# A change to a kernel

A Trainium2 kernel in Tile for eight cores. Each change is traced through the code before it is run; then its result is given, and at the end why.

## The inputs

From the reference program:

~~~python
kernel_name = 'mk_prb_d1_jaxref_r4_c28868'
~~~

The reference program's inputs, by name, type and shape, before any split over the cores:

~~~text
L0_attn_x: bfloat16 [4, 512, 512]
L0_attn_Wq: bfloat16 [512, 512]
L0_attn_bq: bfloat16 [512]
L0_attn_Wk: bfloat16 [512, 512]
L0_attn_bk: bfloat16 [512]
L0_attn_Wv: bfloat16 [512, 512]
L0_attn_bv: bfloat16 [512]
L0_attn_Wo: bfloat16 [512, 512]
L0_attn_bo: bfloat16 [512]
L0_ffn_gate_cp: bfloat16 [8134]
L0_ffn_up_cp: bfloat16 [8134]
L0_ffn_down_cp: bfloat16 [8134]
~~~

## The kernel

This version passes the check below. Lines that stand in the diff are not repeated here, as marked.

~~~python
import numpy as np
import ml_dtypes
import concourse.bass as bass
from concourse import mybir
from concourse.libnrt import ArmIdentity, get_dma_mask_from_physical
BF = mybir.dt.bfloat16
F32 = mybir.dt.float32
I32 = mybir.dt.int32
AF = mybir.ActivationFunctionType
OP = mybir.AluOpType
ET = mybir.EngineType
AX = mybir.AxisListType
NCTRL = 8134
NB, BQ, NTAP = 52, 20, 6
KR = BQ * NTAP
XW = 1033
PADL = 8
SAFE = 60.0
GROUPS = [list(range(8))]
NARM = 128
KOFF = [0, 512, 896, 1152]
def input_shard_spec():
    return {
        "L0_attn_x": (("core_b", "hbm"), None, None),
        "L0_attn_Wq": (None, "core_a"),
        "L0_attn_Wk": (None, "core_a"),
        "L0_attn_Wv": (None, "core_a"),
        "L0_attn_Wo": ("core_a", None),
        "L0_attn_bq": ("core_a",),
        "L0_attn_bk": ("core_a",),
        "L0_attn_bv": ("core_a",),
    }
def _xq(ql):
    return (ql // 140) * 139 + ql % 140
def _spline_tables():
    n = 2048 * 512
    t = np.linspace(0.0, NCTRL - 1.0, n, dtype=np.float64)
    i = np.clip(np.floor(t).astype(np.int64), 0, NCTRL - 2)
    f = (t - i).astype(np.float32).astype(np.float64)
    f2, f3 = f * f, f * f * f
    co = np.stack([0.5 * (-f + 2 * f2 - f3), 0.5 * (2 - 5 * f2 + 3 * f3),
                   0.5 * (f + 4 * f2 - 3 * f3), 0.5 * (-f2 + f3)])
    idx = np.stack([np.clip(i + k, 0, NCTRL - 1) for k in (-1, 0, 1, 2)])
    nt = np.zeros((8, BQ, NTAP, NB, 128), np.float64)
    base = []
    ql = np.arange(1024)
    x = _xq(ql)
    pp = np.arange(128)
    for c in range(8):
        s = (1024 * c + ql)[:, None] * 128 + pp[None, :]
        ix = idx[:, s] - x[None, :, None]
        lo = int(ix.min())
        assert ix.max() - lo < NTAP, (c, lo, ix.max())
        base.append(lo)
        for k in range(4):
            np.add.at(nt, (c, (ql % BQ)[:, None], ix[k] - lo, (ql // BQ)[:, None], pp[None, :]), co[k][s])
# ... lines 57 to 103 stand in the diff
    wq_d, wk_d, wv_d, wo_d = (ins["L0_attn_W" + s] for s in "qkvo")
    bq_d, bk_d, bv_d, bo_d = (ins["L0_attn_b" + s] for s in "qkvo")
    cps = [ins["L0_ffn_%s_cp" % s] for s in ("gate", "up", "down")]
    out_d = outs[0].rearrange("b s d -> (b s) d")
    nt_np, base = _spline_tables()
# ... lines 109 to 126 stand in the diff
            return psC.tile([128, 512], F32, name=name, tag="C")
        cpad = dr.tile([PADL + 3 * NCTRL + 64], BF, name="cpad")
        def cpd(w):
            return dict(out=cpad[PADL + w * NCTRL:PADL + (w + 1) * NCTRL].rearrange("(a b) -> a b", a=14), in_=cps[w][:].rearrange("(a b) -> a b", a=14))
        warm = sb.tile([128, 512], BF, name="warm")
        nc.vector.memset(warm[:], 0.0)
        x_sb = sb.tile([128, 4, 512], BF, name="x_sb")
        xr = x_d[0].rearrange("(t p) f -> p t f", p=128)
        nc.sync.dma_start(out=x_sb[:, 0:2, :], in_=xr[:, 0:2, :])
        nc.scalar.dma_start(out=x_sb[:, 2:4, :], in_=xr[:, 2:4, :])
        nc.sync.dma_start(**cpd(0))
        nc.scalar.dma_start(**cpd(1))
# ... lines 139 to 151 stand in the diff
            wsb[nm_] = sb.tile([128, 4, 256], BF, name="w" + nm_)
        nc.scalar.dma_start(out=wsb["q"][:], in_=wq_d[:].rearrange("(c p) n -> p c n", p=128))
        bqk = sb.tile([128, 4], BF, name="bqk")
        nc.gpsimd.dma_start(out=bqk[:, 0:2], in_=bq_d[:].rearrange("(g p) -> p g", p=128))
        nc.gpsimd.dma_start(out=bqk[:, 2:4], in_=bk_d[:].rearrange("(g p) -> p g", p=128))
        cpb = sb.tile([KR, 3, XW], BF, name="cpb")
        off = nc.sync.snap((pid * 65066 + 371) // 64)
        for w in range(3):
            srcw = cpad[bass.ds(off + w * NCTRL, XW)]
            srcw = bass.AP(tensor=srcw.tensor, offset=srcw.offset, ap=[[0, BQ], [1, NTAP], [1, XW]])
            nc.sync.dma_start(out=cpb[:, w, :], in_=srcw)
        nt = sb.tile([KR, NB, 128], BF, name="nt")
        def ntload(a, b):
            nc.sync.dma_start(out=nt[:, a:b, :].rearrange("p a b -> p (a b)"),
                              in_=NTD[bass.ds(pid, 1), :, a * 128:b * 128].rearrange("a p f -> (a p) f"))
        ntload(0, 16)
        ntload(16, 32)
        nc.sync.dma_start(out=wsb["k"][:], in_=wk_d[:].rearrange("(c p) n -> p c n", p=128))
# ... lines 170 to 176 stand in the diff
        nc.sync.dma_start(out=bob[:], in_=bo_d[:].unsqueeze(0).to_broadcast([128, 512]))
        wo = sb.tile([128, 2, 512], BF, name="wo")
        nc.sync.dma_start(out=wo[:], in_=wo_d[:].rearrange("(g p) n -> p g n", p=128))
# ... lines 180 to 189 stand in the diff
        mh = sb.tile([128, 4], F32, name="mh")
        nc.gpsimd.memset(mh[:], -0.5)
        warmup(13)
        arms = {a.logical: a for a in (ArmIdentity(k, n=NARM) for k in range(NARM))}
        def mask(a, b):
            return get_dma_mask_from_physical(a.pa.phys, b.pa.phys)
        def bits(m):
            return bin(m).count("1")
        def send(arm, peer, dst, src, sem):
            cc.remote_dma(dst, src, remote_sem=sem, pid=peer.pa.pnc, routing_id=peer.pa.rid, dma_engine_mask=mask(arm, peer))
        st = sb.tile([128, 4, 6], F32, name="st")
        mv = sb.tile([128, 4, 2], F32, name="mv")
        ve = sb.tile([128, 4], F32, name="ve")
        rs = sb.tile([128, 4], F32, name="rs")
        xn = sb.tile([128, 4, 512], BF, name="xn")
        xnT = sb.tile([128, 4, 512], BF, name="xnT")
        sl = [slice(0, 2), slice(2, 4)]
        for t2 in range(2):
            for t in range(2 * t2, 2 * t2 + 2):
                nc.vector.bn_stats(st[:, t, :], x_sb[:, t, :])
            for t in range(2 * t2, 2 * t2 + 2):
                nc.vector.bn_aggr(mv[:, t, :], st[:, t, :])
            nc.vector.tensor_scalar_add(ve[:, sl[t2]], mv[:, sl[t2], 1], 1e-5)
            nc.gpsimd.tensor_tensor(rs[:, sl[t2]], ve[:, sl[t2]], mh[:, sl[t2]], op=OP.pow)
        for t in range(4):
            nc.vector.tensor_scalar(xn[:, t, :], x_sb[:, t, :], mv[:, t, 0:1], rs[:, t:t + 1], op0=OP.subtract, op1=OP.mult)
            tp = psF.tile([128, 4, 128], BF, name="tp", tag="F")
# ... lines 217 to 223 stand in the diff
        qT = sb.tile([128, 2, 512], BF, name="qT")
        kT = sb.tile([128, 2, 512], BF, name="kT")
        v = sb.tile([128, 4, 256], BF, name="v")
        R = sb.tile([KR, NB, 3, BQ], BF, name="R")
# ... lines 228 to 241 stand in the diff
                nc.tensor.matmul(pk[:], lhsT=wsb["k"][:, c, g * 128:(g + 1) * 128], rhs=xnT[:, c, :], start=c == 0, stop=c == 3)
            nc.scalar.activation(kT[:, g, :], pk[:], AF.Identity, bias=bqf[:, 2 + g:3 + g])
        def vv(t2):
            pv = psC.tile([128, 2, 256], F32, name="pv", tag="C")
            for tt in range(2):
                t = t2 * 2 + tt
                for c in range(4):
                    nc.tensor.matmul(pv[:, tt, :], lhsT=xnT[:, c, t * 128:(t + 1) * 128], rhs=wsb["v"][:, c, :], start=c == 0, stop=c == 3)
            nc.vector.tensor_tensor(v[:, t2 * 2:t2 * 2 + 2, :], pv[:], bvb[:].unsqueeze(1).to_broadcast([128, 2, 256]), op=OP.add)
        def masks(w):
            m = rmaskh if w == 2 else rmask
            i0 = cpb[:, w, 0:973].rearrange("p (g x) -> p g x", g=7)
            i0 = bass.AP(tensor=i0.tensor, offset=i0.offset, ap=[list(i0.ap[0]), [139, 7], [20, 7], [1, 20]])
            nc.vector.tensor_tensor(R[:, 0:49, w, :].rearrange("p (g b) q -> p g b q", g=7), i0,
# ... lines 256 to 263 stand in the diff
                if b >= NB:
                    break
                m = min(BQ, nq - b8 * BQ)
                nc.tensor.matmul(ps[:, :, b8 * BQ:b8 * BQ + m], lhsT=nt[:, b, :], rhs=R[:, b, :, 0:m], start=True, stop=True)
            o0, no = bk * 40, nq // 4
            lo = o0
            while lo < o0 + no:
                hi = min(o0 + no, (lo // 128 + 1) * 128)
                nc.scalar.copy(wgu[:, lo // 128, :, :, lo % 128:lo % 128 + hi - lo],
                               ps[:, 0:2, (lo - o0) * 4:(hi - o0) * 4].rearrange("p w (o c) -> p w c o", c=4))
                lo = hi
            nh = nq // 16
            for h in range(2):
                nc.vector.tensor_copy(wd8[:, h, 0, :].rearrange("p (i o) -> p i o", i=8)[:, :, bk * 10:bk * 10 + nh],
# ... lines 278 to 314 stand in the diff
        def av(g, kt):
            n = 512 - kt * 128
            if kt == 0:
                pcl[g] = (bankC("pc"), bankC("pl"))
            pc, pl = pcl[g]
            for h in range(4):
                r = slice(32 * h, 32 * h + 32)
                nc.tensor.matmul(pc[r, kt * 128:512], lhsT=v[:, kt, (g * 4 + h) * 32:(g * 4 + h) * 32 + 32], rhs=P[g][:, h, KOFF[kt]:KOFF[kt] + n],
                                 start=kt == 0, stop=kt == 3)
            for h in range(4):
                r = slice(32 * h, 32 * h + 32)
                nc.tensor.matmul(pl[r, kt * 128:512], lhsT=ones[:, 0:32], rhs=P[g][:, h, KOFF[kt]:KOFF[kt] + n], start=kt == 0, stop=kt == 3)
        later = []
        def drain(n):
            for _ in range(min(n, len(later))):
                later.pop(0)()
        def ctxev(g):
            pc, pl = pcl[g]
            num = sb.tile([128, 512], F32, name="num%d" % g)
            den = sb.tile([128, 512], F32, name="den%d" % g)
# ... lines 335 to 347 stand in the diff
        def norms():
# ... lines 349 to 355 stand in the diff
        def flag(mx):
            pt = bankC("pt")
            nc.tensor.matmul(pt[0:1, 0:128], lhsT=mx[:], rhs=ident, start=True, stop=True)
            row = sb.tile([1, 128], F32, name="row")
            nc.vector.tensor_copy(row[:], pt[0:1, 0:128])
            bnd = sb.tile([1, 1], F32, name="bnd")
            jk = sb.tile([1, 64], F32, name="jk")
            nc.vector.tensor_tensor_reduce(out=jk[:], in0=row[:, 0:64], in1=row[:, 64:128], scale=1.0, scalar=0.0, op0=OP.mult, op1=OP.max, accum_out=bnd[:])
            fl = sb.tile([1, 1], I32, name="fl")
            nc.vector.tensor_scalar(fl[:], bnd[:], SAFE * SAFE, None, op0=OP.is_gt)
            return fl
# ... lines 367 to 386 stand in the diff
        its = {}
        def ffn(i, w):
            if i < 4:
                ks, rhs, dst = range(2 * i, 2 * i + 2), xo[:, :, 0].rearrange("p c a b -> p c (a b)"), it_sb[:, 0, 2 * i:2 * i + 2].rearrange("p k a b -> p k (a b)")
            else:
                q, po = i % 2, (i - 4) // 2
                ks, rhs, dst = range(4 * q, 4 * q + 4), xo[:, :, 1, po], it_sb[:, 1, 4 * q:4 * q + 4, po]
            n = 512 // len(ks)
# ... lines 395 to 401 stand in the diff
                nc.scalar.activation(th[:], pt[:], AF.Tanh, scale=0.5)
                sg = wkp.tile([128, len(ks), n], BF, name="sg")
                nc.vector.scalar_tensor_tensor(sg[:], th[:], 1.0, pt[:], op0=OP.add, op1=OP.mult)
                its[i] = sg
            else:
                nc.vector.tensor_tensor(dst, its[i][:], pt[:], op=OP.mult)
        part = sb.tile([128, 2, 512], BF, name="part")
# ... lines 409 to 440 stand in the diff
        warmup(3)
        for w in range(3):
            masks(w)
        for g in range(2):
            qq(g)
# ... lines 446 to 460 stand in the diff
        ffn(0, 0)
        fl = flag(mx)
        ffn(0, 1)
# ... lines 464 to 516 stand in the diff
~~~

## The check

Each version is built for the chip and then run in the instruction-level simulator with its race detector on. The run must end, and the outputs must be finite and agree with the reference within bounds. A version can fail by a data race, a semaphore race, a deadlock, NaN or inf, wrong values, a read of memory that it has not written, or a refusal by the build. The simulator fills memory that was never written with NaN and refuses most reads of bytes that still belong to an earlier tile. Tile gives a tile its slot at its first write; tiles of one tag take their slots in the order in which the code first writes them, while other ready work may be reordered; a deadlock over slots is found when the kernel is built.

## Change 1, to the kernel above

~~~diff
--- before.py
+++ after.py
@@ -57,47 +57,57 @@
     assert min(base) + PADL >= 0
     assert max(base) + NTAP + XW <= NCTRL + 64
     return nt.reshape(8, KR, NB * 128).astype(ml_dtypes.bfloat16), base
+SLOPE = 2.0 ** (-0.5 * (np.arange(16) + 1))
 def _attn_tables():
-    slope = 2.0 ** (-0.5 * (np.arange(16) + 1))
-    out = np.zeros((8, 128, 56), np.float32)
-    p = np.arange(128)
+    out = np.zeros((8, 128, 40), np.float32)
     for c in range(8):
         half = c // 4
-        cf = 1.0 / 16 if half else 1.0
-        for j in range(8):
-            for kt in range(4):
-                out[c, :, j * 4 + kt] = slope[half * 8 + j] * (kt * 128 + p - 511.0)
         for g in range(2):
-            out[c, :, 32 + g] = (1.0 / np.sqrt(32.0)) / slope[g * 4 + p // 32]
-        for qt in range(4):
-            out[c, :, 36 + qt * 4:40 + qt * 4] = cf * (384 - 128 * qt)
-        out[c, :, 52] = cf
+            for qt in range(4):
+                for h in range(4):
+                    out[c, :, g * 16 + qt * 4 + h] = SLOPE[half * 8 + g * 4 + h] * (384 - 128 * qt)
+        out[c, :, 32] = 1.0 / 16 if half else 1.0
+        for h in range(4):
+            out[c, 32 * h, 36 + h] = 1.0
     return out
+def _bf(a):
+    return np.asarray(a, np.float32).astype(ml_dtypes.bfloat16)
 def _shift_tables():
-    out = np.zeros((8, 128, 512), np.float32)
+    out = np.zeros((8, 128, 2, 512), ml_dtypes.bfloat16)
     q = np.arange(512)
-    r = np.arange(128) % 32
     for c in range(8):
-        cf = 1.0 / 16 if c // 4 else 1.0
-        out[c] = np.where(r[:, None] == 0, -cf * (q[None, :] - 511.0), (q[None, :] % 128) // 4 == r[:, None] - 1)
-    return out.astype(ml_dtypes.bfloat16)
+        for g in range(2):
+            for h in range(4):
+                sl = SLOPE[c // 4 * 8 + g * 4 + h]
+                hi = _bf(sl)
+                lo = _bf(sl - np.float32(hi))
+                o = out[c, 32 * h:32 * h + 32, g]
+                o[0] = _bf(-sl * (q - 511.0))
+                for r in range(1, 16):
+                    o[r] = _bf((q % 128) // 8 == r - 1)
+                o[16] = o[18] = hi
+                o[17] = o[19] = lo
+    return out
+def _aug_tables():
+    out = np.zeros((32, 4, 2, 128), np.float32)
+    k = np.arange(128)
+    out[0] = 1.0
+    for r in range(1, 16):
+        out[r, :, 0, :] = np.where(k >= 8 * r, -30000.0, 0.0)
+    for kt in range(4):
+        out[16:18, kt] = 128.0 * kt - 512.0
+        out[18:20, kt] = k + 1.0
+    return np.tile(_bf(out), (4, 1, 1, 1))
 def _const_tables():
-    out = np.zeros((128, 128 + BQ * 2 + 128 + 256 + 96), np.float32)
+    out = np.zeros((128, 128 + BQ * 2 + 128 + 32), np.float32)
     out[:, 0:128] = np.eye(128)
     for r in range(KR):
         out[r, 128 + r // NTAP] = 1.0
         out[r, 128 + BQ + r // NTAP] = 0.5
     out[:, 168:296] = 1.0
     a = np.arange(128)
-    r = a % 32
-    out[:, 296:424] = np.where(r[:, None] == 0, 1.0, np.where(a[None, :] >= 4 * r[:, None], -30000.0, 0.0))
-    out[:, 424:552] = (a[:, None] // 4 == r[None, :] - 1) & (r[None, :] > 0)
-    m = np.arange(32) % 4
-    own = (a[:, None] // 32 == m[None, :]).astype(np.float32)
-    for g in range(2):
-        out[:, 552 + 32 * g:584 + 32 * g] = own * 2.0 ** -(g * 4.0 + m + 1)
-    out[:, 616:648] = own
-    return out.astype(ml_dtypes.bfloat16)
+    out[:, 296:328] = a[:, None] // 32 == np.arange(32)[None, :] % 4
+    return _bf(out)
 def kernel(tc, ins, outs):
     nc = tc.nc
     x_d = ins["L0_attn_x"]
@@ -109,18 +119,19 @@
     NTD = nc.inline_tensor(nt_np, name="spline_nt")
     ATD = nc.inline_tensor(_attn_tables(), name="attn_tab")
     STD = nc.inline_tensor(_shift_tables(), name="shift_tab")
+    GTD = nc.inline_tensor(_aug_tables(), name="aug_tab")
     CTD = nc.inline_tensor(_const_tables(), name="const_tab")
     for c in range(8):
         assert (c * 65066 + 371) // 64 == base[c] + PADL
     sb = tc.sbuf_pool(name="sb", bufs=1)
-    psA = tc.psum_pool(name="psA", bufs=4)
+    psA = tc.psum_pool(name="psA", bufs=1)
     psF = tc.psum_pool(name="psF", bufs=2)
     psC = tc.psum_pool(name="psC", bufs=2)
     dr = tc.tile_pool(name="dr", bufs=1, space=bass.MemoryType.DRAM)
     wk = tc.sbuf_pool(name="wkp", bufs=3)
     with sb as sb, psA as psA, psF as psF, psC as psC, dr as dr, wk as wkp, tc.manual_schedule():
         def bankA(name):
-            return psA.tile([128, 512], F32, name=name, tag="A")
+            return psA.tile([128, 4, 512], F32, name=name, tag="A")
         def bankF(name):
             return psF.tile([128, 512], F32, name=name, tag="F")
         def bankC(name):
@@ -139,13 +150,12 @@
         nc.gpsimd.dma_start(**cpd(2))
         nc.gpsimd.dma_start(out=cpad[0:PADL].unsqueeze(0), in_=cps[0][0:PADL].unsqueeze(0))
         nc.gpsimd.dma_start(out=cpad[PADL + 3 * NCTRL:PADL + 3 * NCTRL + 64].unsqueeze(0), in_=cps[0][0:64].unsqueeze(0))
-        ct = sb.tile([128, 648], BF, name="ct")
+        ct = sb.tile([128, 328], BF, name="ct")
         nc.sync.dma_start(out=ct[:], in_=CTD[:])
         ident, rmask, rmaskh, ones = ct[:, 0:128], ct[0:KR, 128:148], ct[0:KR, 148:168], ct[:, 168:296]
-        augd, mpat = ct[:, 296:424], ct[:, 424:552]
-        hsq, hsk = [ct[:, 552:584], ct[:, 584:616]], ct[:, 616:648]
+        hsel = ct[:, 296:328]
         pid = nc.sync.partition_id()
-        at = sb.tile([128, 56], F32, name="at")
+        at = sb.tile([128, 40], F32, name="at")
         nc.sync.dma_start(out=at[:], in_=ATD[bass.ds(pid, 1), :, :].rearrange("a p f -> (a p) f"))
         wsb = {}
         for nm_, d in (("q", wq_d), ("k", wk_d), ("v", wv_d)):
@@ -170,7 +180,9 @@
         ntload(32, 52)
         nc.sync.dma_start(out=wsb["v"][:], in_=wv_d[:].rearrange("(c p) n -> p c n", p=128))
         nm = sb.tile([128, 2, 512], BF, name="nm")
-        nc.sync.dma_start(out=nm[:], in_=STD[bass.ds(pid, 1), :, :].rearrange("a p f -> p a f").to_broadcast([128, 2, 512]))
+        nc.sync.dma_start(out=nm[:], in_=STD[bass.ds(pid, 1), :, :, :].rearrange("a p g f -> (a p) g f"))
+        aug = sb.tile([128, 4, 2, 128], BF, name="aug")
+        nc.sync.dma_start(out=aug[:], in_=GTD[:])
         bvb = sb.tile([128, 256], BF, name="bvb")
         nc.gpsimd.dma_start(out=bvb[:], in_=bv_d[:].unsqueeze(0).to_broadcast([128, 256]))
         bob = sb.tile([128, 512], BF, name="bob")
@@ -180,10 +192,10 @@
         pidv = nc.vector.partition_id()
         halfv = pidv // 4
         def warmup(n):
-            wp = bankA("wp")
+            wp = bankC("wp")
             for _ in range(n):
                 nc.tensor.matmul(wp[:], lhsT=warm[:, 0:128], rhs=warm[:], start=True, stop=True)
-        gu = [sb.tile([128, 4, 1024], BF, name="gu%d" % i) for i in range(2)]
+        gu = [sb.tile([128, 2, 2, 4, 128], BF, name="gu%d" % i) for i in range(1, 4)]
         dw = sb.tile([128, 8, 512], BF, name="dw")
         rb = [sb.tile([128, 512], BF, name="rb%d" % i) for i in range(2)]
         ob = [sb.tile([128, 8, n], BF, name="ob%d" % i) for i, n in enumerate((512, 256, 256))]
@@ -217,7 +229,7 @@
             for c in range(4):
                 nc.tensor.transpose(tp[:, c, :], xn[:, t, c * 128:(c + 1) * 128], ident)
             nc.scalar.copy(xnT[:, :, t * 128:(t + 1) * 128], tp[:])
-        cc_cm = tc.collective(replica_groups=GROUPS, shared_outs=[gu[0][:], gu[1][:], dw[:], rb[0][:], rb[1][:]] + [o[:] for o in ob], sems=8)
+        cc_cm = tc.collective(replica_groups=GROUPS, shared_outs=[t[:] for t in gu + [dw] + rb] + [o[:] for o in ob], sems=9)
         cc = cc_cm.__enter__()
         bqf = sb.tile([128, 4], F32, name="bqf")
         nc.vector.tensor_copy(bqf[:], bqk[:])
@@ -228,14 +240,14 @@
         wgu = sb.tile([128, 2, 2, 4, 128], BF, name="wgu")
         wd8 = sb.tile([128, 2, 4, 512], BF, name="wd8")
         M = sb.tile([128, 2, 4, 4], F32, name="M")
-        Mt = sb.tile([128, 2, 4, 4, 32], BF, name="Mt")
+        Mt = sb.tile([128, 4, 4, 32], BF, name="Mt")
         P = [sb.tile([128, 4, 1280], BF, name="P%d" % g) for g in range(2)]
         ctx = sb.tile([128, 2, 2, 2, 128], BF, name="ctx")
         def qq(g):
             pq = bankC("pq")
             for c in range(4):
                 nc.tensor.matmul(pq[:], lhsT=wsb["q"][:, c, g * 128:(g + 1) * 128], rhs=xnT[:, c, :], start=c == 0, stop=c == 3)
-            nc.vector.tensor_scalar(qT[:, g, :], pq[:], bqf[:, g:g + 1], at[:, 32 + g:33 + g], op0=OP.add, op1=OP.mult)
+            nc.vector.tensor_scalar(qT[:, g, :], pq[:], bqf[:, g:g + 1], float(1.0 / np.sqrt(32.0)), op0=OP.add, op1=OP.mult)
         def kk(g):
             pk = bankF("pk")
             for c in range(4):
@@ -256,8 +268,11 @@
                                     m.unsqueeze(1).unsqueeze(1).to_broadcast([KR, 7, 7, BQ]), op=OP.mult)
             nc.vector.tensor_tensor(R[:, 49:52, w, :], cpb[:, w, 973:1033].rearrange("p (b q) -> p b q", b=3),
                                     m.unsqueeze(1).to_broadcast([KR, 3, BQ]), op=OP.mult)
+        spl = {}
         def spline(bk):
-            ps = psA.tile([128, 3, 160], F32, name="ps", tag="A")
+            if bk % 4 == 0:
+                spl[0] = bankA("ps")
+            ps = spl[0][:, bk % 4, 0:480].rearrange("p (w q) -> p w q", w=3)
             nq = 160 if bk < 6 else 64
             for b8 in range(8):
                 b = bk * 8 + b8
@@ -278,37 +293,37 @@
                                       ps[:, 2, 0:nq].rearrange("p (o h i) -> p h i o", h=2, i=8)[:, h])
         def smax(g, qt):
             kw = (qt + 1) * 128
-            s2 = [bankA("s2") for _ in range(4)]
+            s2 = bankA("s2")
             for h in range(4):
                 r = slice(32 * h, 32 * h + 32)
-                nc.tensor.matmul(s2[h][:, 0:kw], lhsT=qT[r, g, qt * 128:qt * 128 + 128], rhs=kT[r, g, 0:kw], start=True, stop=True)
-            for h in range(4):
-                junk = wkp.tile([128, 512], BF, name="junk")
-                nc.vector.tensor_tensor_reduce(out=junk[:, 0:kw], in0=s2[h][:, 0:kw], in1=wt[:, 512 - kw:512], scale=1.0, scalar=-1e30,
-                                               op0=OP.add, op1=OP.max, accum_out=M[:, g, qt, h:h + 1])
+                nc.tensor.matmul(s2[:, h, 0:kw], lhsT=qT[r, g, qt * 128:qt * 128 + 128], rhs=kT[r, g, 0:kw], start=True, stop=True)
+            for h in range(4):
+                full = wkp.tile([128, 512], F32, name="full")
+                nc.vector.scalar_tensor_tensor(full[:, 0:kw], wt[:, 512 - kw:512], float(SLOPE[g * 4 + h]), s2[:, h, 0:kw], op0=OP.mult, op1=OP.add)
+                nc.vector.reduce_max(M[:, g, qt, h:h + 1], full[:, 0:kw], axis=AX.X)
         def nmx(g):
-            nc.vector.tensor_tensor(Mt[:, g, :, :, 0], at[:, 36:52].rearrange("p (a b) -> p a b", a=4), M[:, g], op=OP.subtract)
-            tp = psA.tile([128, 4, 128], BF, name="tpm", tag="A")
+            nc.vector.memset(Mt[:], 0.0)
+            nc.vector.tensor_tensor(Mt[:, :, :, 0], at[:, g * 16:g * 16 + 16].rearrange("p (a b) -> p a b", a=4), M[:, g], op=OP.subtract)
+            tp = psC.tile([128, 4, 128], BF, name="tpm", tag="C")
             for qt in range(4):
-                nc.tensor.transpose(tp[:, qt, :], Mt[:, g, qt].rearrange("p a b -> p (a b)"), ident)
-            nc.vector.tensor_copy(nm[:, g, :], tp[:].rearrange("p a b -> p (a b)"))
+                nc.tensor.transpose(tp[:, qt, :], Mt[:, qt].rearrange("p a b -> p (a b)"), ident)
+            for h in range(4):
+                r = slice(32 * h, 32 * h + 1)
+                nc.vector.tensor_copy(nm[r, g, :], tp[r].rearrange("p a b -> p (a b)"))
         def sexp(g, kt):
             n = 512 - kt * 128
-            s1 = [bankA("s1") for _ in range(4)]
+            s1 = bankA("s1")
             for h in range(4):
                 r = slice(32 * h, 32 * h + 32)
-                nc.tensor.matmul(s1[h][:, 0:n], lhsT=kT[r, g, kt * 128:kt * 128 + 128], rhs=qT[r, g, kt * 128:512], start=True, stop=False)
+                nc.tensor.matmul(s1[:, h, 0:n], lhsT=kT[r, g, kt * 128:kt * 128 + 128], rhs=qT[r, g, kt * 128:512], start=True, stop=False)
             for h in range(4):
                 r = slice(32 * h, 32 * h + 32)
-                nc.tensor.matmul(s1[h][:, 0:128], lhsT=augd[r, :], rhs=nm[r, g, kt * 128:kt * 128 + 128], start=False, stop=kt == 3)
+                nc.tensor.matmul(s1[:, h, 0:128], lhsT=aug[r, kt, 0, :], rhs=nm[r, g, kt * 128:kt * 128 + 128], start=False, stop=kt == 3)
             if kt < 3:
                 for h in range(4):
-                    r = slice(32 * h, 32 * h + 1)
-                    nc.tensor.matmul(s1[h][:, 128:n], lhsT=ones[r, :], rhs=nm[r, g, kt * 128 + 128:512], start=False, stop=True, tile_position=(32 * h, 0))
-            for h in range(4):
-                j = g * 4 + h
-                nc.scalar.activation(P[g][:, h, KOFF[kt]:KOFF[kt] + n], s1[h][:, 0:n], AF.Exp,
-                                     bias=at[:, j * 4 + kt:j * 4 + kt + 1], scale=float(2.0 ** (-0.5 * (j + 1))))
+                    r = slice(32 * h, 32 * h + 32)
+                    nc.tensor.matmul(s1[:, h, 128:n], lhsT=aug[r, kt, 1, :], rhs=nm[r, g, kt * 128 + 128:512], start=False, stop=True)
+            nc.scalar.activation(P[g][:, :, KOFF[kt]:KOFF[kt] + n], s1[:, :, 0:n], AF.Exp)
             dg = P[g][:, :, KOFF[kt]:KOFF[kt] + 128]
             nc.gpsimd.affine_select(dg, dg, pattern=[[0, 4], [1, 128]], compare_op=OP.is_ge, fill=0.0, base=0, channel_multiplier=-1)
         pcl = {}
@@ -335,13 +350,28 @@
             nc.scalar.copy(den[:], pl[:])
             nc.scalar.copy(num[:], pc[:])
             pcl[g] = (num, den)
-        def ctxo(g, t):
-            pc, pl = pcl[g]
-            c = slice(t * 128, (t + 1) * 128)
-            rl = wkp.tile([128, 128], F32, name="rl")
-            nc.vector.reciprocal(rl[:], pl[:, c])
-            po = 1 - halfv if t < 2 else halfv
-            nc.vector.tensor_tensor(ctx[:, g, t % 2, bass.ds(po, 1), :].rearrange("p a b -> p (a b)"), pc[:, c], rl[:], op=OP.mult)
+        def rowsel(g):
+            num, den = pcl[g]
+            lt = bankC("lt")
+            for t in range(4):
+                nc.tensor.matmul(lt[:, 4 * t:4 * t + 4], lhsT=den[:, t * 128:(t + 1) * 128], rhs=at[:, 36:40], start=True, stop=True)
+            rf = sb.tile([128, 16], F32, name="rf%d" % g)
+            rh = sb.tile([128, 2, 16], BF, name="rh%d" % g)
+            nc.vector.reciprocal(rf[:], lt[:, 0:16])
+            nc.vector.tensor_copy(rh[:, 0, :], rf[:])
+            nc.vector.tensor_tensor(rh[:, 1, :], rf[:], rh[:, 0, :], op=OP.subtract)
+            pcl[g] = (num, rh)
+        def ctxo(g):
+            num, rh = pcl[g]
+            bc = bankC("bc")
+            for t in range(4):
+                for p in range(2):
+                    nc.tensor.matmul(bc[:, t * 128:(t + 1) * 128], lhsT=rh[:, p, 4 * t:4 * t + 4].unsqueeze(2).to_broadcast([128, 4, 32]), rhs=ident, start=p == 0, stop=p == 1)
+            for half in range(2):
+                po = halfv if half else 1 - halfv
+                c = slice(half * 256, half * 256 + 256)
+                nc.vector.tensor_tensor(ctx[:, g, :, bass.ds(po, 1), :].rearrange("p s a t -> p s (a t)"), num[:, c].rearrange("p (s t) -> p s t", s=2),
+                                        bc[:, c].rearrange("p (s t) -> p s t", s=2), op=OP.mult)
         sq = sb.tile([128, 2, 2, 512], BF, name="sq")
         def square(w):
             nc.vector.tensor_tensor(sq[:, w], (qT, kT)[w][:], (qT, kT)[w][:], op=OP.mult)
@@ -349,7 +379,7 @@
             pn = bankF("pn")
             for i in range(4):
                 w, g = i // 2, i % 2
-                nc.tensor.matmul(pn[32 * i:32 * i + 32, :], lhsT=hsk if w else hsq[g], rhs=sq[:, w, g, :], start=True, stop=True)
+                nc.tensor.matmul(pn[32 * i:32 * i + 32, :], lhsT=hsel, rhs=sq[:, w, g, :], start=True, stop=True)
             mx = sb.tile([128, 1], BF, name="mx")
             nc.vector.reduce_max(mx[:], pn[:], axis=AX.X)
             return mx
@@ -367,20 +397,26 @@
         def true_max(fl):
             unsafe = nc.values_load(fl[0:1, 0:1], engines=(ET.PE, ET.DVE), min_val=0, max_val=1)
             with tc.If(unsafe == 1, preferred_fallthrough_block=False):
-                nc.vector.tensor_copy(Mt[:].rearrange("p a b c d -> p (a b) (c d)"), mpat.unsqueeze(1).to_broadcast([128, 8, 128]))
                 for g in range(2):
                     for qt in range(4):
                         smax(g, qt)
                     nmx(g)
-        def sendgu(oh):
+        def sendgu():
             for arm in tc.SwitchCoreId([ET.Pool], n=NARM):
-                r = arm.logical % 8
-                tot = 0
-                for i in range(4):
+                for i in range(1, 4):
                     peer = arms[arm.logical ^ i]
-                    send(arm, peer, gu[oh][:, r % 4, :], wgu[:, oh].rearrange("p a b c -> p (a b c)"), cc.sems[oh])
-                    tot += bits(mask(peer, arm))
-                cc.wait_inc(cc.sems[oh], tot, acquire=[gu[oh][:]])
+                    send(arm, peer, gu[i - 1][:], wgu[:], cc.sems[i - 1])
+                for i in range(1, 4):
+                    cc.wait_inc(cc.sems[i - 1], bits(mask(arms[arm.logical ^ i], arm)), acquire=[gu[i - 1][:]])
+        def senddw():
+            v8 = wd8[:].rearrange("p h d (u v f) -> p h d u v f", u=2, v=2)
+            for e in range(2):
+                nc.gpsimd.tensor_copy(v8[:, :, 1, :, e], v8[:, :, 0, :, 1 - e])
+            for d in range(2):
+                for e in range(2):
+                    nc.gpsimd.tensor_copy(v8[:, :, 2 + d, e], v8[:, :, d, 1 - e])
+            inc = cc.remote_dma_broadcast_einops(dw[:], wd8[:].rearrange("p a b f -> p (a b) f"), remote_sem=cc.sems[3], rearrange="R p S f -> S p R f")
+            cc.wait_inc(cc.sems[3], inc, acquire=[dw[:]])
         it_sb = sb.tile([128, 2, 8, 2, 128], BF, name="it_sb")
         xo = sb.tile([128, 4, 2, 2, 128], BF, name="xo")
         xb = sb.tile([128, 2, 512], F32, name="xb")
@@ -395,7 +431,7 @@
             pt = psF.tile([128, len(ks), n], F32, name="pgu", tag="F")
             for j, k in enumerate(ks):
                 for c in range(4):
-                    nc.tensor.matmul(pt[:, j, :], lhsT=gu[k // 4][:, k % 4, (w * 4 + c) * 128:(w * 4 + c + 1) * 128],
+                    nc.tensor.matmul(pt[:, j, :], lhsT=(gu[k // 2 - 1] if k > 1 else wgu)[:, k % 2, w, c, :],
                                      rhs=rhs[:, c], start=c == 0, stop=c == 3)
             if w == 0:
                 th = wkp.tile([128, len(ks), n], F32, name="th")
@@ -409,32 +445,32 @@
         mine = [sb.tile([128, 512], BF, name="mine%d" % i) for i in range(2)]
         accs = {}
         def down(st_, po, lo=0, hi=512):
-            key = (st_, po, lo)
-            acc = accs[key] = bankA("acc")
+            if not accs:
+                accs["all"] = bankA("acc")
+            acc = accs[st_, po, lo] = accs["all"][:, 2 * st_ + po, lo:hi]
             for k in range(8):
-                ic = 2 * (k % 4) + k // 4
-                nc.tensor.matmul(acc[:, 0:hi - lo], lhsT=it_sb[:, st_, k, po, :], rhs=dw[:, lo // 64:hi // 64, ic * 64:(ic + 1) * 64], start=k == 0, stop=False)
+                nc.tensor.matmul(acc, lhsT=it_sb[:, st_, k, po, :], rhs=dw[:, lo // 64:hi // 64, k * 64:(k + 1) * 64], start=k == 0, stop=False)
             for g in range(2):
-                nc.tensor.matmul(acc[:, 0:hi - lo], lhsT=ctx[:, g, st_, po, :], rhs=wo[:, g, lo:hi], start=False, stop=g == 1)
-        def sendpart(st_):
-            nc.scalar.copy(part[:, st_, :], accs[st_, 0, 0][:])
-            for arm in tc.SwitchCoreId([ET.Pool], n=NARM):
-                peer = arms[arm.logical ^ 4]
-                send(arm, peer, rb[st_][:], part[:, st_, :], cc.sems[3 + st_])
-                cc.wait_inc(cc.sems[3 + st_], bits(mask(peer, arm)), acquire=[rb[st_][:]])
+                nc.tensor.matmul(acc, lhsT=ctx[:, g, st_, po, :], rhs=wo[:, g, lo:hi], start=False, stop=g == 1)
+        def pcopy(st_):
+            nc.scalar.copy(part[:, st_, :], accs[st_, 0, 0])
         def addpart(st_):
             nc.vector.tensor_tensor(xb[:, st_, :], xb[:, st_, :], rb[st_][:], op=OP.add)
         def final(st_, lo, hi):
-            nc.vector.tensor_tensor(mine[st_][:, lo:hi], accs[st_, 1, lo][:, 0:hi - lo], xb[:, st_, lo:hi], op=OP.add)
-        def sendout(parts):
+            nc.vector.tensor_tensor(mine[st_][:, lo:hi], accs[st_, 1, lo], xb[:, st_, lo:hi], op=OP.add)
+        def exchange(parts, st_=None):
             for arm in tc.SwitchCoreId([ET.Pool], n=NARM):
                 r = arm.logical % 8
-                root = arms[arm.logical - r]
-                for n, st_, lo, hi in parts:
-                    send(arm, root, ob[n][:, (r % 4) * 2 + r // 4, :], mine[st_][:, lo:hi], cc.sems[5 + n])
+                root, peer = arms[arm.logical - r], arms[arm.logical ^ 4]
+                for n, s_, lo, hi in parts:
+                    send(arm, root, ob[n][:, (r % 4) * 2 + r // 4, :], mine[s_][:, lo:hi], cc.sems[6 + n])
+                if st_ is not None:
+                    send(arm, peer, rb[st_][:], part[:, st_, :], cc.sems[4 + st_])
+                    cc.wait_inc(cc.sems[4 + st_], bits(mask(peer, arm)), acquire=[rb[st_][:]])
                 if r == 0:
-                    for n, st_, lo, hi in parts:
-                        cc.wait_inc(cc.sems[5 + n], sum(bits(mask(arms[arm.logical + k], root)) for k in range(8)), acquire=[ob[n][:]])
+                    for n, s_, lo, hi in parts:
+                        cc.wait_inc(cc.sems[6 + n], sum(bits(mask(arms[arm.logical + k], root)) for k in range(8)), acquire=[ob[n][:]])
+        def store(parts):
             with tc.If(pid == 0):
                 for n, st_, lo, hi in parts:
                     nc.sync.dma_start(out=out_d.rearrange("(r t p) f -> p r t f", r=8, t=2)[:, :, st_, lo:hi], in_=ob[n][:])
@@ -446,15 +482,14 @@
         square(0)
         for bk in range(4):
             spline(bk)
-        sendgu(0)
         for g in range(2):
             kk(g)
         for bk in range(4, 7):
             spline(bk)
+        sendgu()
         square(1)
         for i, src in ((0, 1 - halfv), (1, halfv)):
             nc.vector.tensor_copy(xo[:, :, :, i, :], xnT[:, :, bass.ds(src * 256, 256)].rearrange("p c (s t) -> p c s t", s=2))
-        sendgu(1)
         vv(0)
         mx = norms()
         vv(1)
@@ -464,53 +499,62 @@
         wt = sb.tile([128, 512], F32, name="wt")
         nc.gpsimd.iota(wt[:], pattern=[[1, 512]], base=-511, channel_multiplier=0, allow_small_or_imprecise_dtypes=True)
         nc.gpsimd.affine_select(wt[:, 384:512], wt[:, 384:512], pattern=[[-1, 128]], compare_op=OP.is_ge, fill=-3e7, base=0, channel_multiplier=1)
-        nc.gpsimd.tensor_scalar(wt[:], wt[:], at[:, 52:53], None, op0=OP.mult)
+        nc.gpsimd.tensor_scalar(wt[:], wt[:], at[:, 32:33], None, op0=OP.mult)
         true_max(fl)
-        def dwork(h):
-            nc.vector.tensor_copy(wd8[:, h, 1:4, :], wd8[:, h, 0, :].unsqueeze(1).to_broadcast([128, 3, 512]))
-        later.extend([lambda: dwork(0), lambda: dwork(1)])
-        steps = [(g, kt) for g in range(2) for kt in range(4)]
-        for i in range(1, 5):
-            a = 2 * i - 2
-            sexp(*steps[a])
-            ffn(i, 0)
-            drain(1)
-            if a:
-                av(*steps[a - 1])
-            if i == 3:
-                ctxev(0)
-                later.extend([lambda t=t: ctxo(0, t) for t in range(4)])
-            sexp(*steps[a + 1])
-            drain(1)
-            ffn(i, 1)
-            av(*steps[a])
-            if i == 2:
-                inc = cc.remote_dma_broadcast_einops(dw[:], wd8[:].rearrange("p a b f -> p (a b) f"), remote_sem=cc.sems[2], rearrange="R p S f -> S p R f")
-                cc.wait_inc(cc.sems[2], inc, acquire=[dw[:]])
-        ffn(5, 0)
+        sexp(0, 0)
+        ffn(1, 0)
+        sexp(0, 1)
+        av(0, 0)
+        ffn(1, 1)
+        senddw()
+        sexp(0, 2)
+        av(0, 1)
+        ffn(2, 0)
+        sexp(0, 3)
+        av(0, 2)
+        ffn(2, 1)
+        av(0, 3)
+        ctxev(0)
+        sexp(1, 0)
+        ffn(3, 0)
+        rowsel(0)
+        sexp(1, 1)
+        ffn(3, 1)
+        ctxo(0)
+        sexp(1, 2)
+        av(1, 0)
+        ffn(4, 0)
+        av(1, 1)
+        sexp(1, 3)
+        ffn(4, 1)
+        av(1, 2)
         av(1, 3)
         ctxev(1)
-        later.extend([lambda t=t: ctxo(1, t) for t in (0, 2, 1, 3)])
+        nc.vector.tensor_tensor(xb[:], x_sb[:, bass.ds(halfv * 2, 2), :], bob[:].unsqueeze(1).to_broadcast([128, 2, 512]), op=OP.add)
+        ffn(5, 0)
+        rowsel(1)
         ffn(5, 1)
-        drain(2)
+        ctxo(1)
         ffn(6, 0)
-        drain(9)
-        nc.vector.tensor_tensor(xb[:], x_sb[:, bass.ds(halfv * 2, 2), :], bob[:].unsqueeze(1).to_broadcast([128, 2, 512]), op=OP.add)
         down(0, 0)
-        sendpart(0)
+        pcopy(0)
+        exchange([], 0)
+        ffn(6, 1)
         down(0, 1)
-        down(1, 0)
-        sendpart(1)
-        ffn(6, 1)
-        ffn(7, 0)
         addpart(0)
         final(0, 0, 512)
-        sendout([(0, 0, 0, 512)])
+        down(1, 0)
+        pcopy(1)
+        exchange([(0, 0, 0, 512)], 1)
+        store([(0, 0, 0, 512)])
+        ffn(7, 0)
         ffn(7, 1)
         down(1, 1, 0, 256)
         addpart(1)
         final(1, 0, 256)
         down(1, 1, 256, 512)
         final(1, 256, 512)
-        sendout([(1, 1, 0, 256), (2, 1, 256, 512)])
+        last = [(1, 1, 0, 256), (2, 1, 256, 512)]
+        exchange(last)
+        store(last)
         cc_cm.__exit__(None, None, None)
~~~

### Trace

1. The diff in order.
- Tables: `SLOPE` becomes a global. `_attn_tables` is (8,128,40), `_shift_tables` (8,128,2,512), the new `_aug_tables` (128,4,2,128), `_const_tables` 328 columns.
- Pools: psA goes to `bufs=1` with a `[128, 4, 512]` F32 tile, and `wp` moves to tag C.
- Loads: `ct` and `at` are reshaped, `nm` is loaded from a reshaped table; `aug` is new.
- `gu` becomes three `[128, 2, 2, 4, 128]` tiles; sems go from 8 to 9.
- `qq`, `spline`, `smax`, `nmx`, `sexp`: new scaling, one A tile each (spline shares one per four blocks), tpm in tag C.
- `ctxo` is split into `rowsel` and `ctxo`, with tiles `lt` and `bc` in C. `norms` uses `hsel`.
- `sendgu`, `senddw`, `ffn`, `down`, `exchange`, `store`: new exchange order and indices.
- Main sequence: explicit order, `later` unused.

2. PSUM space. One A tile is 4 x 512 x 4 = 8 KiB, four banks, once. F and C take two banks each. The total is eight of eight banks, so it fits.

3. Could one A slot deadlock? First writes run: `ps` at bk 0, `ps` at bk 4, `s2` tiles inside the If, eight `s1` tiles, one `acc`. The second `ps` waits for the copies of bk 0 to 3, which need only earlier PE work. `s1` of (0,1) waits for the Exp of (0,0), which needs matmuls already issued. `if not accs:` allocates `acc` once at `down(0, 0)`, after `sexp(1, 3)`, and nothing follows it in A. No cycle.

4. Tag C with two slots. `av(0,0)` takes `pc` and `pl`, both held to `ctxev(0)`; between them only `sexp` (A) and `ffn` (F) take new PSUM tiles. Then `lt`, `bc`, and `av(1,0)` takes the next two. `lt` is freed by `nc.vector.reciprocal(rf[:], lt[:, 0:16])` and `bc` by the multiplies of `ctxo(0)`, both before `av(1, 0)` in code. After `ctxev(1)` come `lt` and `bc` again. tpm is used within `true_max`, when no `pc` is open. It closes.

5. Bank rules in `sexp`. The four K=32 row tiles h write `s1[:, h, ...]`, so row tile h always lands in bank h. The Trainium skill's PSUM page makes different row tiles in one bank a collision; here there is none. The first matmul clears the bank and covers 0:n; the second adds on 0:128 and the third on 128:n, no other group in that bank. The Exp reads 4 x n across four banks, at most 2048 elements per partition.

6. Do the aug values give the same softmax? For head slope sl, row 0 gives -sl*(q-511); rows 16 and 17 give sl*(128kt-512); rows 18 and 19 give sl*(k+1). The sum is sl*(128kt+k-q). Is bf16 rounding of row 0 (up to about 361, error near 1) harmful? It is a constant per query and cancels between numerator and denominator. Slopes keep hi plus lo parts, and the multipliers are exact integers. For q in block r-1 of eight, -30000 falls on k >= 8r; block 15 needs none; the rest goes to `affine_select`. Variant 1 has zeros in rows 1 to 15. Rows 20 to 31 are zero in both tables, so K=32 reads only written data. `np.tile` yields 128 partitions.

7. The If path. wt is scaled by cf, and 1/16 times `SLOPE[g*4+h]` is the slope eight places later. For block qt the wt slice is k-127-128qt, so M + sl*(128qt-384) is the true maximum, and `at[...]` holds sl*(384-128qt): row 0 is -max. Mt is cleared by memset before column 0 is written; the transpose puts head h on partition 32h, and only rows `slice(32 * h, 32 * h + 1)` of nm are replaced, so the table rows survive. Engines used are PE and DVE, the pair given to `values_load`.

8. Norm bound. qT is now q/sqrt(32) with no slope division, so plain `hsel` replaces the slope-squared selector. Consistent.

9. `rowsel` and `ctxo`. `at[:, 36:40]` has 1 at partition 32h, column 36+h; lhsT `den` is F32 as well. `lt[token, 4t+h]` is that head's denominator, equal over the 32 rows. rh holds hi and lo. Then lhsT is rh broadcast to [128,4,32], 128 columns, with rhs `ident`: `bc[32h+j, token]` is the reciprocal. Is a 3-D stationary operand with step 0 legal? SBUF dim 0 is the partition and later dims are plain element steps, which the Trainium skill's SBUF page describes as the operand format; FWL's column step range includes 0. No printed line shows the builder's shape check, so some risk stays. Starts at p==0 for successive t clear bits only after the previous t finished. The multiply has one PSUM input; s is t%2, and po is `1 - halfv` for t<2, as before.

10. gu exchange. Core r sends all wgu to r^i into `gu[i-1]`, so receiver r has r^i there. Semaphore i-1 counts one sender, and the wait uses `mask(arms[arm.logical ^ i], arm)`, that sender's mask. All three sends precede the waits on every core. k = 2i+oh: k=0,1 read wgu, k=2 reads `gu[0]`, k=7 reads `gu[2]` with oh 1. The 5-D send operands have equal contiguous shapes; how remote_dma folds them is not printed.

11. Does dw follow that permutation? The old index `2 * (k % 4) + k // 4` is 2*src+oh. With f=128 covering oh and 64 columns, (u,v) is src. Destination d needs position i to hold src d^i. d=1 flips v: `v8[:, :, 0, :, 1 - e]`. d=2 and 3 flip u of d=0 and 1. For d=3, i=1 (u=0,v=1): from d=1 at (1,1), from d=0 at (1,0), src 2 = 3^1. Correct. The broadcast slot is S=4h+d, matching the destination. All d are written before the broadcast, with Tile ordering the Pool copies.

12. Semaphores: gu 0-2, dw 3, rb 4-5, ob 6-8, nine in all, each with one use. `exchange` sends before it waits on each core. The second exchange needs `final(0)`, which needs rb[0] from the first; no core's first send depends on a peer's second. Pool holds `affine_select` (0,2) behind the dw wait, but every core reaches `senddw` after only the gu exchange, so there is no ring.

13. `down`. Banks 0, 1, 2 hold (0,0), (0,1), (1,0); bank 3 holds two column halves. Does the second half's start clear the first? Its group is already finished, and only bits clear, not data. The read by `final(1, 0, 256)` and the later PE write share a bank, and Tile serializes a same-bank pair of engines. `it_sb` for `down(1, 0)` comes from ffn 4 and 5, and for (1,1) from 6 and 7; both precede. ctx for both g is written by `ctxo(0)` and `ctxo(1)` before `down(0, 0)`.

14. SBUF: gu falls from 16 to 12 KiB; aug adds 2 KiB and `full` about 3 KiB over `junk`; Mt shrinks. There is no net growth.

15. Weighing: no order, slot, count or value fault was found. The riskiest new access is the relative-order dw permutation, closed by `v8[:, :, 2 + d, e], v8[:, :, d, 1 - e]` against `k * 64`. The leftover doubt is builder acceptance of the broadcast stationary operand and the 5-D remote send. The forecast is a pass.

Verdict before the run: it passes the check (chance of passing: 79 in 100).

### Result

The version was refused by the build.

~~~text
AssertionError: matmul: the stationary operand (lhsT) lowers to [[32, 128], [1, 4], [0, 32]], which must be a [K, M] pattern with exactly one free dimension (got 3 dims including the partition dim); slice or rearrange lhsT so its free dims merge (the compiler back end: "RHS AP can only have one free dimension")
~~~

## Trying a fix

Step 9 named this risk: the stationary broadcast in `ctxo` lowers to `[[32, 128], [1, 4], [0, 32]]`, and its step-0 dimension cannot merge with the head dimension. The repair stores the 32 repeats in `rh`, so that the 128 columns form one contiguous dimension. The other printed stationary operands already have one.

~~~diff
--- before.py
+++ after.py
@@ -357,8 +357,9 @@
                 nc.tensor.matmul(lt[:, 4 * t:4 * t + 4], lhsT=den[:, t * 128:(t + 1) * 128], rhs=at[:, 36:40], start=True, stop=True)
             rf = sb.tile([128, 16], F32, name="rf%d" % g)
-            rh = sb.tile([128, 2, 16], BF, name="rh%d" % g)
+            rh = sb.tile([128, 2, 16, 32], BF, name="rh%d" % g)
             nc.vector.reciprocal(rf[:], lt[:, 0:16])
-            nc.vector.tensor_copy(rh[:, 0, :], rf[:])
-            nc.vector.tensor_tensor(rh[:, 1, :], rf[:], rh[:, 0, :], op=OP.subtract)
+            rfb = rf[:].unsqueeze(2).to_broadcast([128, 16, 32])
+            nc.vector.tensor_copy(rh[:, 0], rfb)
+            nc.vector.tensor_tensor(rh[:, 1], rfb, rh[:, 0], op=OP.subtract)
             pcl[g] = (num, rh)
         def ctxo(g):
@@ -367,5 +368,5 @@
             for t in range(4):
                 for p in range(2):
-                    nc.tensor.matmul(bc[:, t * 128:(t + 1) * 128], lhsT=rh[:, p, 4 * t:4 * t + 4].unsqueeze(2).to_broadcast([128, 4, 32]), rhs=ident, start=p == 0, stop=p == 1)
+                    nc.tensor.matmul(bc[:, t * 128:(t + 1) * 128], lhsT=rh[:, p, 4 * t:4 * t + 4, :].rearrange("p a b -> p (a b)"), rhs=ident, start=p == 0, stop=p == 1)
             for half in range(2):
                 po = halfv if half else 1 - halfv
~~~

Each `lhsT` becomes 128 adjacent bf16 columns, 32 equal ones per head, so `bc` gets the same reciprocals from the same hi and lo parts. The two `rh` tiles take 2 KiB per partition each, close to 4 KiB more, which should fit. PSUM and semaphores are untouched. The build stopped before the later exchanges, so the 5-D remote send of `wgu` and the permuted broadcast of `wd8` are still untried and carry most of the risk. Chance of passing: 76 in 100.

The patched version passed the check.

The run confirms that the whole version builds and agrees with the reference; it was not run on a chip. The patch cures the fault and keeps the selector matmuls, giving up only the compact `rh`. One forecast sentence is wrong in part: "The build stopped before the later exchanges" does not hold for `wgu` and `wd8`, since `sendgu()` and `senddw()` stand before `ctxo(0)`. What was still open for them was the rest of the build, such as the scheduling, and the simulated run.

## Why change 1 failed

The build wants a matmul's stationary operand to have one free dimension, a rule that comes from the message itself. Here the two free dimensions would merge only if the outer step equalled the inner count times the inner step, and for the broadcast 1 is not 32 x 0. Before the change `ctxo` had no matmul: VectorE took the reciprocal of `pl`, whose 32 rows per head already held the same sums.

On a chip. The build refuses this version, so no program exists and nothing reaches a chip.

The trace in hindsight. Step 9 asked the right question of the right line, "Is a 3-D stationary operand with step 0 legal?", then leaned the wrong way. It cited the general operand format and FWL's column step range. That range concerns one step between columns; it does not license two free dimensions. The general format covers operands of every kind, while the build puts its own, narrower limit on a matmul's lhsT. Step 15 repeated the doubt as a leftover, but ranked the dw permutation as the riskiest new access.

The printed code gave a warning: other printed stationary operands, such as `ones[:, 0:32]`, `hsel`, `aug[r, kt, 0, :]` and `gu` with `w, c, :`, each have one free run, and this was the only one with a broadcast.

Step 10's 5-D send operands were not at fault: the patched version leaves them as they are and passes. Step 12 is wrong that Pool holds `affine_select` of (0,2) behind the dw wait: by default `cc.wait_inc` only declares the count and holds no engine, and this core's later accesses of `dw` wait for it. This had no part in the refusal.

To carry over. When a change feeds a matmul's lhsT through a broadcast or a multi-dimensional view, write out its step/count pairs and check that the free dimensions merge into one; the build refused an inner step of 0 under an outer step of 1.
